# A change to a kernel

A Trainium2 kernel in Tile for eight cores. Each change is traced through the code before it is run; then its result is given, and at the end why.

## The inputs

From the reference program:

~~~python
kernel_name = 'mk_seq_preln_d1_jaxref_r8_b6d8a0'
~~~

The reference program's inputs, by name, type and shape, before any split over the cores:

~~~text
L0_attn_x: bfloat16 [16, 512, 128]
L0_attn_wq: bfloat16 [128, 128]
L0_attn_wk: bfloat16 [128, 128]
L0_attn_wv: bfloat16 [128, 128]
L0_attn_wo: bfloat16 [128, 128]
L0_ffn_wqkv: bfloat16 [2, 128, 1536]
L0_ffn_q_scale: bfloat16 [2, 64]
L0_ffn_k_scale: bfloat16 [2, 64]
L0_ffn_wo: bfloat16 [2, 512, 128]
L0_ffn_ln_g: bfloat16 [2, 128]
L0_ffn_ln_b: bfloat16 [2, 128]
L0_ffn_w1: bfloat16 [2, 128, 682]
L0_ffn_b1: bfloat16 [2, 682]
L0_ffn_w2: bfloat16 [2, 341, 128]
L0_ffn_b2: bfloat16 [2, 128]
~~~

## The kernel

This version passes the check below.

~~~python
import math
from contextlib import ExitStack
import numpy as np
import ml_dtypes
import concourse.tile as tile
from concourse import bass, mybir
BF = mybir.dt.bfloat16
F32 = mybir.dt.float32
I32 = mybir.dt.int32
ACTF = mybir.ActivationFunctionType
ALU = mybir.AluOpType
NB, S, D, HS = 2, 512, 128, 256
HID = 341
RG = [list(range(8))]
CH = ((0, 128), (128, 128), (256, 85))
def input_shard_spec():
    return {"L0_attn_x": (("core_a", "core_b", "hbm"), None, None)}
def _tables():
    bf = ml_dtypes.bfloat16
    c = {}
    c["ident"] = np.eye(128)
    c["cmat"] = np.eye(128) - 1.0 / 128
    c["inv128"] = np.full((128, 1), 1.0 / 128)
    sel = np.zeros((128, 2))
    sel[:64, 0] = 1
    sel[64:, 1] = 1
    c["sel"] = sel
    pos = np.arange(S)
    fr = 1.0 / 10000.0 ** (np.arange(0, 8, 2) / 8.0)
    ang = np.repeat(pos[:, None] * fr[None, :], 2, axis=-1)
    cos, sin = np.cos(ang).T, np.sin(ang).T
    kinds = {"q": "ABAB", "k": "AABB"}
    tabs = {}
    for nm, parts in kinds.items():
        perm = np.zeros((128, 4, 4, 4, 8))
        tab = np.zeros((4, 4, 8, S))
        for p, kind in enumerate(parts):
            for d in range(8):
                tab[:, p, d] = cos[d] if kind == "A" else sin[d]
                for g in range(4):
                    for j in range(4):
                        base = (4 * g + j) * 8
                        if kind == "A":
                            perm[base + d, g, j, p, d] = 1.0
                        elif d % 2 == 0:
                            perm[base + d + 1, g, j, p, d] = -1.0
                        else:
                            perm[base + d - 1, g, j, p, d] = 1.0
        c["perm" + nm] = perm.reshape(128, 512)
        tabs[nm] = tab.reshape(128, S)
    c["tabq"], c["tabk"] = tabs["q"], tabs["k"]
    half = np.arange(0, 64, 2)
    inv = 1.0 / 10000.0 ** (half / 64.0)
    f = pos[:, None] * inv[None, :]
    base = (half + 0.4 * 64) / (1.4 * 64)
    scale = base[None, :] ** ((pos - S // 2) / 32.0)[:, None]
    def dup(a):
        a = np.concatenate([a, a], axis=1).T
        return np.concatenate([a, a], axis=0)
    rot = np.zeros((128, 128))
    for h in range(2):
        for d in range(32):
            rot[h * 64 + d + 32, h * 64 + d] = -1.0
            rot[h * 64 + d, h * 64 + d + 32] = 1.0
    c["rot"] = rot
    esel = np.zeros((128, 8, 128))
    for i in range(8):
        for h in range(2):
            esel[2 * i + h, i, 64 * h:64 * h + 64] = 1
    c["esel"] = esel.reshape(128, -1)
    c["cq"], c["ck"] = dup(np.cos(f) * scale), dup(np.cos(f) / scale)
    c["sq"], c["sk"] = dup(np.sin(f) * scale), dup(np.sin(f) / scale)
    return {k: np.ascontiguousarray(v.astype(np.float32).astype(bf)) for k, v in c.items()}
def kernel(tc, ins, outs):
    nc = tc.nc
    out = outs[0]
    P = 128
    tabs = _tables()
    names = list(tabs)
    off = {}
    o = 0
    for n in names:
        off[n] = o
        o += tabs[n].shape[1]
    packed = np.concatenate([tabs[n] for n in names], axis=1)
    cst_d = nc.inline_tensor(packed, name="cst_pack")
    with ExitStack() as es:
        cp = es.enter_context(tc.sbuf_pool(name="consts", bufs=1))
        wk = es.enter_context(tc.sbuf_pool(name="work", bufs=2))
        fw = es.enter_context(tc.sbuf_pool(name="fw", bufs=2))
        a1p = es.enter_context(tc.sbuf_pool(name="a1p", bufs=2))
        sm = es.enter_context(tc.sbuf_pool(name="sm", bufs=4))
        ps_s = es.enter_context(tc.psum_pool(name="ps_s", bufs=2))
        ps_m = es.enter_context(tc.psum_pool(name="ps_m", bufs=3))
        ps_a = es.enter_context(tc.psum_pool(name="ps_a", bufs=1))
        def pm(shape=(P, 512), dt=F32):
            return ps_m.tile(list(shape), dt, name="pm", tag="pm")
        def psc(shape=(P, 2, 512)):
            return ps_s.tile(list(shape), F32, name="sc", tag="sc")
        x_sb = cp.tile([P, NB, 4, D], BF, name="x_sb")
        xin = ins["L0_attn_x"].rearrange("b (t p) d -> p b t d", p=P)
        C = {}
        grp = (("ident", "cmat", "inv128", "sel"), ("permq", "permk"), ("tabq", "tabk"), ("rot", "esel"), ("cq", "ck", "sq", "sk"))
        hold = (cp, fw, cp, cp, fw)
        def cload(eng, gi):
            a = off[grp[gi][0]]
            e = off[grp[gi][-1]] + tabs[grp[gi][-1]].shape[1]
            kw = {} if hold[gi] is cp else {"tag": "qkA", "bufs": 3}
            t = hold[gi].tile([P, e - a], BF, name=f"cst{gi}", **kw)
            for n in grp[gi]:
                C[n] = t[:, off[n] - a:off[n] - a + tabs[n].shape[1]]
            eng.dma_start(out=t[:], in_=cst_d[:, a:e])
            return t
        w1a = cp.tile([P, 4, D], BF, name="w1a")
        nc.sync.dma_start(out=x_sb[:, 0], in_=xin[:, 0])
        cload(nc.scalar, 0)
        for i, n in enumerate(("wq", "wk")):
            nc.sync.dma_start(out=w1a[:, i, :], in_=ins["L0_attn_" + n][:, :])
        cload(nc.scalar, 1)
        for i, n in enumerate(("wv", "wo")):
            nc.sync.dma_start(out=w1a[:, 2 + i, :], in_=ins["L0_attn_" + n][:, :])
        tab1 = cload(nc.scalar, 2)
        nc.sync.dma_start(out=x_sb[:, 1], in_=xin[:, 1])
        rows = cp.tile([20, P], BF, name="rows")
        nc.gpsimd.memset(rows[:], 0.0)
        for i, (n, a, e, c) in enumerate((("q_scale", 0, 64, 0), ("q_scale", 0, 64, 64), ("k_scale", 0, 64, 0), ("k_scale", 0, 64, 64),
                                          ("ln_g", 0, P, 0), ("ln_b", 0, P, 0))):
            k = (0, 0, 1, 1, 2, 3)[i]
            nc.sync.dma_start(out=rows[2 * k:2 * k + 2, c:c + e - a], in_=ins["L0_ffn_" + n][:, a:e])
        for part in range(2):
            for i, (a, n) in enumerate(CH):
                k = 4 + 3 * part + i
                nc.sync.dma_start(out=rows[2 * k:2 * k + 2, 0:n], in_=ins["L0_ffn_b1"][:, part * HID + a:part * HID + a + n])
        wqkv = cp.tile([P, 2, 1536], BF, name="wqkv")
        w1r = cp.tile([P, 2, 2 * HID], BF, name="w1r")
        wo2 = cp.tile([P, 2, 4, D], BF, name="wo2")
        w2 = cp.tile([P, 2, 3, D], BF, name="w2")
        nc.sync.dma_start(out=wqkv[:, 0], in_=ins["L0_ffn_wqkv"][0])
        cload(nc.sync, 3)
        cload(nc.sync, 4)
        nc.sync.dma_start(out=wo2[:].rearrange("p l g n -> p (l g) n"), in_=ins["L0_ffn_wo"].rearrange("l (g p) n -> p (l g) n", p=P))
        nc.sync.dma_start(out=w1r[:], in_=ins["L0_ffn_w1"].rearrange("l d n -> d l n"))
        nc.gpsimd.memset(w2[:, :, 2, :], 0.0)
        for l in range(2):
            nc.sync.dma_start(out=w2[:, l, 0:2, :], in_=ins["L0_ffn_w2"][l, 0:256, :].rearrange("(g p) n -> p g n", p=P))
        nc.sync.dma_start(out=w2[0:85, :, 2, :], in_=ins["L0_ffn_w2"][:, 256:341, :].rearrange("l p n -> p l n"))
        nc.sync.dma_start(out=w2[96:97, :, 2, :], in_=ins["L0_ffn_b2"][:, :].unsqueeze(0))
        nc.sync.dma_start(out=wqkv[:, 1], in_=ins["L0_ffn_wqkv"][1])
        one = cp.tile([1, 1], BF, name="one")
        nc.vector.memset(one[:], 1.0)
        eps5 = cp.tile([P, 1], F32, name="eps5")
        nc.vector.memset(eps5[:], 1e-5)
        x1T = [cp.tile([P, NB, HS], F32, name=f"x1T{h}") for h in range(2)]
        xfT = [cp.tile([P, NB, HS], F32, name=f"xfT{h}") for h in range(2)]
        kTs, vos, ves, rnTs = {}, {}, {}, {}
        for b in range(NB):
            rnTs[b] = cp.tile([P, HS], BF, name=f"rnT{b}")
            nc.gpsimd.memset(rnTs[b][:], 0.0)
            for l in range(2):
                kTs[b, l] = cp.tile([P, 4, 64 + S], BF, name=f"kT{b}{l}")
                nc.gpsimd.memset(kTs[b, l][:, :, 0:64], 0.0)
                vos[b, l] = cp.tile([P, 4, 8, 65], BF, name=f"vo{b}{l}")
                nc.gpsimd.memset(vos[b, l][:, :, :, 64:65], 1.0)
                ves[b, l] = cp.tile([P, 4, 8, 65], BF, name=f"ve{b}{l}")
                nc.gpsimd.memset(ves[b, l][0:64, 0, :, :], 0.0)
        hids = []
        for h in range(2):
            hid = cp.tile([P, 3, S], BF, name=f"hid{h}")
            nc.gpsimd.memset(hid[64:128, 2, :], 0.0)
            nc.gpsimd.memset(hid[96:97, 2, :], 1.0)
            hids.append(hid)
        carry = [cp.tile([P, NB, 1], BF, name=f"carry{s}") for s in range(4)]
        id32 = cp.tile([P, P], F32, name="id32")
        nc.gpsimd.tensor_copy(id32[:], C["ident"])
        wT = {}
        for i, n in enumerate(("q", "k")):
            pt = pm()
            nc.tensor.matmul(pt[:], lhsT=w1a[:, i, :], rhs=C["perm" + n], start=True, stop=True)
            wT[n] = cp.tile([P, 512], BF, name="wT" + n)
            nc.vector.tensor_copy(wT[n][:], pt[:])
        wvo = cp.tile([P, 2, D], BF, name="wvo")
        pt = pm((P, 2, D))
        for i in range(2):
            nc.tensor.matmul(pt[:, i, :], lhsT=w1a[:, 2 + i, :], rhs=C["ident"], start=True, stop=True)
        nc.vector.tensor_copy(wvo[:], pt[:])
        def group(*gens):
            gens = list(gens)
            while gens:
                for g in list(gens):
                    try:
                        next(g)
                    except StopIteration:
                        gens.remove(g)
        EXPSET = "natural_log_exp_and_others"
        def rsq(dst, src, eps, n):
            ln = sm.tile([P, n], F32, name="ln")
            nc.scalar.activation(ln[:], src, ACTF.Ln, bias=eps)
            nc.scalar.activation(dst, ln[:], ACTF.Exp, scale=-0.5)
        A1 = {}
        def proj1(b):
            xs = x_sb[:, b]
            st = sm.tile([P, 4, 6], F32, name="st")
            mv = sm.tile([P, 4, 2], F32, name="mv")
            for t in range(4):
                nc.vector.bn_stats(out=st[:, t, :], in_=xs[:, t, :])
            for t in range(4):
                nc.vector.bn_aggr(out=mv[:, t, :], in_=st[:, t, :])
            rs = sm.tile([P, 4], F32, name="rs")
            yield 2.5, 0.0
            rsq(rs[:], mv[:, :, 1], eps5[:], 4)
            xn = a1p.tile([P, 4, D], BF, name="xn")
            for t in range(4):
                nc.vector.tensor_scalar(xn[:, t, :], xs[:, t, :], mv[:, t, 0:1], rs[:, t:t + 1],
                                        op0=ALU.subtract, op1=ALU.mult)
            pt = pm(dt=BF)
            for t in range(4):
                nc.tensor.transpose(pt[:, t * P:(t + 1) * P], xn[:, t, :], C["ident"])
            xnT = a1p.tile([P, S], BF, name="xnT")
            nc.vector.tensor_copy(xnT[:], pt[:])
            v = cp.tile([P, 4, 16, 9], BF, name=f"v{b}")
            nc.gpsimd.memset(v[:, :, :, 8:9], 1.0)
            qk = cp.tile([P, 4, 2, S], BF, name=f"qk{b}")
            A1[b] = (qk, v)
            yield 0.5, 0.3
            def qkp(g):
                pt = psc()
                for i, n in enumerate(("q", "k")):
                    nc.tensor.matmul(pt[:, i, :], lhsT=wT[n][:, g * P:(g + 1) * P], rhs=xnT[:], start=True, stop=True)
                nc.vector.tensor_tensor(qk[:, g], pt[:], tab1[:].rearrange("p (a s) -> p a s", a=2),
                                        op=ALU.mult)
            qkp(0)
            pv = pm((P, 4, D))
            for t in range(4):
                nc.tensor.matmul(pv[:, t, :], lhsT=xnT[:, t * P:(t + 1) * P], rhs=wvo[:, 0, :], start=True, stop=True)
            nc.vector.tensor_copy(v[:, :, :, 0:8], pv[:].rearrange("p t (h d) -> p t h d", d=8))
            yield 0.2, 0.0
            for g in range(1, 4):
                qkp(g)
                yield 0.4, 0.0
        def attn1(b, h):
            qk, v = A1[b]
            av = ps_a.tile([P, 2, 16, 9], F32, name="av", tag="pa")
            units = (((0, 256), (1, 128)),) if h == 0 else (((0, 256), (1, 256)), ((2, 256), (3, 128)))
            def avs(g, js, where):
                for i, j in enumerate(js):
                    hd = 4 * g + j
                    for q2 in range(2):
                        qt = 2 * h + q2
                        for kt in range(qt + 1):
                            pr, pi, w = where[kt]
                            c0 = w - HS + q2 * P
                            nc.tensor.matmul(av[:, q2, hd, :], lhsT=pr[:, i, pi + c0:pi + c0 + P], rhs=v[:, kt, hd, :],
                                             start=(kt == 0), stop=(kt == qt))
            pend = []
            for g in range(4):
                for jp in range(2):
                    js = (2 * jp, 2 * jp + 1)
                    where = {}
                    for parts in units:
                        sc = psc()
                        tot = sum(w for _, w in parts)
                        pr = a1p.tile([P, 2, 512], BF, name="pr", bufs=5)
                        o = 0
                        offs = {}
                        for kt, w in parts:
                            for i, j in enumerate(js):
                                r = slice(32 * j, 32 * j + 32)
                                nc.tensor.matmul(sc[:, i, o:o + w], lhsT=qk[r, g, 1, kt * P:(kt + 1) * P],
                                                 rhs=qk[r, g, 0, (h + 1) * HS - w:(h + 1) * HS], start=True, stop=True)
                            where[kt] = (pr, o, w)
                            offs[kt] = o
                            o += w
                        nc.scalar.activation(pr[:, :, 0:tot], sc[:, :, 0:tot], ACTF.Exp, scale=1.0 / math.sqrt(8.0))
                        for kt, w in parts:
                            if kt >= 2 * h:
                                dg = pr[:, :, offs[kt]:offs[kt] + P]
                                nc.gpsimd.affine_select(out=dg, in_=dg, pattern=[[0, 2], [1, P]], compare_op=ALU.is_ge,
                                                        fill=0.0, base=0, channel_multiplier=-1)
                        yield 0.0, tot * 2 / 1200 + 0.05
                    pend.append((g, js, where))
                    if len(pend) > 1:
                        avs(*pend.pop(0))
            for p in pend:
                avs(*p)
            rl = sm.tile([P, 2, 16], F32, name="rl")
            merged = a1p.tile([P, 2, 16, 8], BF, name="merged")
            nc.vector.reciprocal(rl[:], av[:, :, :, 8])
            nc.vector.tensor_tensor(merged[:], av[:, :, :, 0:8], rl[:].unsqueeze(3).to_broadcast([P, 2, 16, 8]), op=ALU.mult)
            pt = pm((P, HS), BF)
            for t in range(2):
                nc.tensor.transpose(pt[:, t * P:(t + 1) * P], merged[:, t].rearrange("p h d -> p (h d)"), C["ident"])
            mT = a1p.tile([P, HS], BF, name="mT")
            nc.vector.tensor_copy(mT[:], pt[:])
            py = pm((P, HS))
            nc.tensor.matmul(py[:], lhsT=wvo[:, 1, :], rhs=mT[:], start=True, stop=False)
            for t in range(2):
                nc.tensor.matmul(py[:, t * P:(t + 1) * P], lhsT=x_sb[:, b, 2 * h + t, :], rhs=C["ident"], start=False, stop=(t == 1))
            nc.vector.tensor_copy(x1T[h][:, b, :], py[:])
            yield 3.5, 0.0
        def lnT(src, dst):
            hc = pm((P, NB, HS))
            nc.tensor.matmul(hc[:], lhsT=C["cmat"], rhs=src, start=True, stop=True)
            hs = wk.tile([P, S], BF, name="hs")
            yield 0.8, 0.0
            nc.scalar.activation(hs[:], hc[:].rearrange("p b t -> p (b t)"), ACTF.Square)
            vr = pm((P, 4))
            for t in range(4):
                nc.tensor.matmul(vr[:, t:t + 1], lhsT=hs[:, t * P:(t + 1) * P], rhs=C["inv128"], start=True, stop=True)
            rb4 = sm.tile([P, 4], BF, name="rb4")
            yield 0.6, 0.5
            rsq(rb4[:], vr[:], eps5[:], 4)
            pb = pm((P, 4, P))
            for t in range(4):
                nc.tensor.matmul(pb[:, t, :], lhsT=rb4[:, t:t + 1].to_broadcast([P, P]), rhs=C["ident"], start=True, stop=True)
            rb = wk.tile([P, NB, HS], BF, name="rbm")
            yield 0.6, 0.3
            last_act[0] = nc.scalar.copy(rb[:], pb[:].rearrange("p (b t) q -> p b (t q)", b=NB))
            nc.vector.tensor_tensor(dst, hc[:], rb[:], op=ALU.mult)
            yield 1.0, 0.5
        HT = {}
        last_act = [None]
        fins = {}
        def ln2(h):
            x1b = wk.tile([P, NB, HS], BF, name="x1b", tag="hn")
            nc.vector.tensor_copy(x1b[:], x1T[h][:])
            yield from lnT(x1b[:], xfT[h][:])
            HT[h, 0] = to_h(h, 0)
            yield 0.8, 0.0
        lw = [None, None]
        cols = cp.tile([P, 20], F32, name="cols")
        lbs = cp.tile([P, 2], BF, name="lbs")
        b1c = cp.tile([P, 2, 6], F32, name="b1c")
        def prep(l):
            w = {}
            if l == 0:
                pc = pm((P, 20), BF)
                nc.tensor.transpose(pc[:], rows[:], C["ident"][0:20, 0:20])
                nc.vector.tensor_copy(cols[:], pc[:])
                nc.vector.tensor_copy(lbs[:], pc[:, 6:8])
                yield 0.5, 0.0
            col = cols[:].rearrange("p (k l) -> p l k", l=2)[:, l, :]
            pb = pm((P, 6))
            for part in range(2):
                for i, (a, n) in enumerate(CH):
                    ci = part * 3 + i
                    cs = part * HID + a
                    nc.tensor.matmul(pb[0:n, ci:ci + 1], lhsT=w1r[:, l, cs:cs + n], rhs=lbs[:, l:l + 1], start=True, stop=True)
            for ci in range(6):
                n = CH[ci % 3][1]
                nc.vector.tensor_tensor(b1c[0:n, l, ci:ci + 1], pb[0:n, ci:ci + 1], col[0:n, 4 + ci:5 + ci], op=ALU.add)
            yield 0.5, 0.0
            w["w1"] = cp.tile([P, 2 * HID], BF, name=f"w1g{l}")
            nc.gpsimd.tensor_scalar(w["w1"][:], w1r[:, l, :], col[:, 2:3], None, op0=ALU.mult)
            w["c"] = cp.tile([P, 2, S], BF, name=f"tc{l}")
            w["s"] = cp.tile([P, 2, S], BF, name=f"ts{l}")
            for n in ("c", "s"):
                for i, m in enumerate(("q", "k")):
                    nc.vector.tensor_scalar(w[n][:, i, :], C[n + m], col[:, i:i + 1], None, op0=ALU.mult)
            lw[l] = w
            yield 0.5, 0.0
        def to_h(h, s):
            hT = wk.tile([P, NB, HS + 2], BF, name=f"hT{h}")
            if h == 0:
                nc.gpsimd.memset(hT[64:128, :, 0:1], 0.0)
            else:
                nc.gpsimd.tensor_copy(hT[64:128, :, 0:1], carry[s][64:128])
            nc.vector.tensor_copy(hT[64:128, :, 1:HS + 1], xfT[h][64:128])
            nc.vector.tensor_copy(hT[0:64, :, 0:HS], xfT[h][0:64])
            if h == 0:
                nc.gpsimd.tensor_copy(carry[s][64:128], hT[64:128, :, HS:HS + 1])
            return hT
        def attn2(b, h, l):
            w = lw[l]
            hT = HT[h, l][:, b, 0:HS]
            kT, vo, ve, rnT = kTs[b, l], vos[b, l], ves[b, l], rnTs[b]
            hsl = slice(h * HS, (h + 1) * HS)
            qkA = fw.tile([P, 2, 2, 2, HS], BF, name="qkA", bufs=3)
            tq = fw.tile([P, 2, 2, 2, HS], BF, name="tq", bufs=3)
            ss = pm((P, 2, 16))
            t1s, t2s = [], []
            for gp in range(2):
                pt = psc((P, 2, 2, HS))
                for a in range(2):
                    for j in range(2):
                        c0 = a * 512 + (2 * gp + j) * P
                        nc.tensor.matmul(pt[:, a, j, :], lhsT=wqkv[:, l, c0:c0 + P], rhs=hT, start=True, stop=True)
                nc.scalar.copy(qkA[:, gp], pt[:])
                sqt = tq[:, gp]
                nc.vector.tensor_tensor(sqt, qkA[:, gp], qkA[:, gp], op=ALU.mult)
                for a in range(2):
                    for j in range(2):
                        for t in range(2):
                            ci = 8 * a + 4 * gp + 2 * j
                            nc.tensor.matmul(ss[:, t, ci:ci + 2], lhsT=sqt[:, a, j, t * P:(t + 1) * P], rhs=C["sel"], start=True, stop=True)
                yield 0.0, 0.95
            yb = sm.tile([P, 32], BF, name="yb")
            lnt = sm.tile([P, 32], F32, name="lnt")
            nc.vector.tensor_scalar(lnt[:], ss[:].rearrange("p t c -> p (t c)"), 1e-24, None, op0=ALU.max)
            for gp in range(2):
                t1 = tq[:, gp]
                nc.vector.tensor_tensor(t1, qkA[:, gp], w["c"][:, :, hsl].unsqueeze(2).to_broadcast([P, 2, 2, HS]), op=ALU.mult)
                t1s.append(t1)
            yield 1.6, 0.0
            rsq(yb[:], lnt[:], 0.0, 32)
            pr_ = pm((16, HS), BF)
            for t in range(2):
                nc.tensor.transpose(pr_[:, t * P:(t + 1) * P], yb[:, 16 * t:16 * t + 16], C["ident"])
            nc.vector.tensor_copy(rnT[0:16, :], pr_[:])
            for gp in range(2):
                t2 = qkA[:, gp]
                nc.vector.tensor_tensor(t2, qkA[:, gp], w["s"][:, :, hsl].unsqueeze(2).to_broadcast([P, 2, 2, HS]), op=ALU.mult)
                t2s.append(t2)
            yield 0.7, 0.35
            pvs = []
            for t in range(2):
                pv = pm()
                nc.tensor.matmul(pv[:], lhsT=hT[:, t * P:(t + 1) * P], rhs=wqkv[:, l, 1024:1536], start=True, stop=True)
                nc.vector.tensor_copy(vo[:, 2 * h + t, :, 0:64], pv[:].rearrange("p (h d) -> p h d", d=64))
            t0 = 2 * h
            nc.sync.dma_start(out=ve[64:128, t0:t0 + 2], in_=vo[0:64, t0:t0 + 2])
            if h == 0:
                nc.sync.dma_start(out=ve[0:64, 1:3], in_=vo[64:128, 0:2])
            else:
                nc.sync.dma_start(out=ve[0:64, 3:4], in_=vo[64:128, 2:3])
            qT = fw.tile([P, 4, HS], BF, name="qT")
            for gp in range(2):
                pb = psc((P, 2, 2, HS))
                for a in range(2):
                    for j in range(2):
                        i = 4 * a + 2 * gp + j
                        nc.tensor.matmul(pb[:, a, j, :], lhsT=C["esel"][:, i * P:(i + 1) * P], rhs=rnT[:], start=True, stop=True)
                rb = fw.tile([P, 2, 2, HS], BF, name="rb")
                nc.scalar.copy(rb[:], pb[:])
                for a in range(2):
                    pq = pm((P, 2, HS))
                    nc.tensor.matmul(pq[:], lhsT=C["ident"], rhs=t1s[gp][:, a], start=True, stop=False)
                    nc.tensor.matmul(pq[:], lhsT=C["rot"], rhs=t2s[gp][:, a], start=False, stop=True)
                    dst = qT[:, 2 * gp:2 * gp + 2, :] if a == 0 else kT[:, 2 * gp:2 * gp + 2, 64 + h * HS:64 + (h + 1) * HS]
                    nc.vector.tensor_tensor(dst, pq[:], rb[:, a], op=ALU.mult)
                yield (0.0 if gp == 0 else 1.5), 0.95
            on = fw.tile([P, 2, 8, 64], BF, name="on")
            for gp in range(2):
                sc = psc((P, 2, 2, 4, 64))
                for j in range(2):
                    g = 2 * gp + j
                    for w4 in range(4):
                        wd = 4 * h + w4
                        for i in range(2):
                            r = slice(64 * i, 64 * i + 64)
                            nc.tensor.matmul(sc[:, i, j, w4, :], lhsT=kT[r, g, 64 * wd:64 * wd + 128],
                                             rhs=qT[r, g, 64 * w4:64 * w4 + 64], start=True, stop=True)
                p2 = fw.tile([P, 2, 2, 4, 64], BF, name="p2")
                nc.scalar.activation(p2[:], sc[:], ACTF.Exp, scale=8.0)
                pf = p2[:].rearrange("p i j w q -> p (i j w) q")
                nc.gpsimd.affine_select(out=pf[0:64], in_=pf[0:64], pattern=[[0, 16], [-1, 64]], compare_op=ALU.is_ge,
                                        fill=0.0, base=0, channel_multiplier=1)
                nc.gpsimd.affine_select(out=pf[64:128], in_=pf[64:128], pattern=[[0, 16], [1, 64]], compare_op=ALU.is_ge,
                                        fill=0.0, base=0, channel_multiplier=-1)
                yield 0.0, 0.95
                for m2 in range(2):
                    m = 2 * h + m2
                    po = pm((P, 4, 65))
                    for j in range(2):
                        for i in range(2):
                            for par in range(2):
                                vv = (vo if par else ve)[:, m, 4 * gp + 2 * j + i, :]
                                nc.tensor.matmul(po[64 * par:64 * par + 64, 2 * j + i, :], lhsT=p2[:, i, j, 2 * m2 + par, :], rhs=vv,
                                                 start=True, stop=True)
                    rl = sm.tile([P, 4], F32, name="rl2")
                    nc.vector.reciprocal(rl[:], po[:, :, 64])
                    nc.vector.tensor_tensor(on[:, m2, 4 * gp:4 * gp + 4, :], po[:, :, 0:64],
                                            rl[:].unsqueeze(2).to_broadcast([P, 4, 64]), op=ALU.mult)
            yield 3.5, 0.0
            oT = fw.tile([P, 4, HS], BF, name="oT")
            pt = pm((P, 4, HS), BF)
            for g in range(4):
                for t in range(2):
                    nc.tensor.transpose(pt[:, g, t * P:(t + 1) * P], on[:, t, 2 * g:2 * g + 2, :].rearrange("p h d -> p (h d)"), C["ident"])
            nc.vector.tensor_copy(oT[:], pt[:])
            py = pm((P, HS))
            for g in range(4):
                nc.tensor.matmul(py[:], lhsT=wo2[:, l, g, :], rhs=oT[:, g, :], start=(g == 0), stop=(g == 3))
            nc.vector.tensor_tensor(xfT[h][:, b, :], py[:], xfT[h][:, b, :], op=ALU.add)
            yield 2.0, 0.0
        def mlp(h, l):
            w = lw[l]
            hid = hids[h]
            hT = to_h(h, 2 * l + 1)
            yield 0.8, 0.0
            hn_ = wk.tile([P, NB, HS], BF, name="hn")
            yield from lnT(hT[:, :, 0:HS], hn_[:])
            hn = hn_[:].rearrange("p b t -> p (b t)")
            if l == 1:
                xx = cp.tile([P, NB, HS], F32, name=f"xx{h}")
                nc.gpsimd.tensor_tensor(xx[:], xfT[h][:], x1T[h][:], op=ALU.add)
            with tc.issue_after(last_act[0].ins):
                nc.scalar.preload_act_table_set("gelu_and_others")
            gls = []
            for i, (a, n) in enumerate(CH):
                pg = pm()
                nc.tensor.matmul(pg[0:n, :], lhsT=w["w1"][:, HID + a:HID + a + n], rhs=hn, start=True, stop=True)
                gl = wk.tile([P, S], BF, name="gl", bufs=3)
                ga = nc.scalar.activation(gl[0:n, :], pg[0:n, :], ACTF.Gelu, bias=b1c[0:n, l, 3 + i:4 + i])
                gls.append(gl)
            with tc.issue_after(ga.ins):
                nc.scalar.preload_act_table_set(EXPSET)
            for i, (a, n) in enumerate(CH):
                gl = gls[i]
                pa = pm()
                nc.tensor.matmul(pa[0:n, :], lhsT=w["w1"][:, a:a + n], rhs=hn, start=True, stop=True)
                nc.vector.scalar_tensor_tensor(hid[0:n, i, :], pa[0:n, :], b1c[0:n, l, i:i + 1], gl[0:n, :], op0=ALU.add, op1=ALU.mult)
            yield 1.5, 4.0
            if l == 0:
                py = pm((P, NB, HS))
                for i, k in enumerate((128, 128, 97)):
                    nc.tensor.matmul(py[:], lhsT=w2[0:k, l, i, :], rhs=hid[0:k, i, :], start=(i == 0), stop=(i == 2))
                nc.vector.tensor_tensor(xfT[h][:], py[:], xfT[h][:], op=ALU.add)
                HT[h, 1] = to_h(h, 2)
                yield 1.5, 0.0
            else:
                py = pm((P, NB, 2, D))
                for b in range(NB):
                    for t in range(2):
                        c0 = b * HS
                        for i, k in enumerate((128, 128, 97)):
                            nc.tensor.matmul(py[:, b, t, :], lhsT=hid[0:k, i, c0 + t:c0 + HS:2], rhs=w2[0:k, l, i, :], start=(i == 0), stop=False)
                        nc.tensor.matmul(py[:, b, t, :], lhsT=xx[:, b, t::2], rhs=id32[:], start=False, stop=True)
                fin = cp.tile([P, NB, 2, D], BF, name=f"fin{h}")
                nc.vector.tensor_copy(fin[:], py[:])
                fins[h] = fin
                yield 0.5, 0.0
        ev = [nc.dram_tensor(f"every{h}", [8, P, NB * 2 * D], BF) for h in range(2)]
        def send(cc, h, sem):
            cc.remote_dma_broadcast_einops(ev[h][:, :, :], fins[h][:].rearrange("p b t d -> p (b t d)"), remote_sem=sem, repeat="R p f -> S R p f")
        nc.scalar.preload_act_table_set(EXPSET)
        group(proj1(0))
        group(attn1(0, 0))
        group(proj1(1))
        group(attn1(1, 0))
        group(prep(0), prep(1))
        group(ln2(0))
        group(attn2(0, 0, 0), attn2(1, 0, 0))
        group(mlp(0, 0))
        group(attn1(0, 1))
        group(attn1(1, 1))
        group(ln2(1))
        group(attn2(0, 0, 1), attn2(1, 0, 1))
        group(attn2(0, 1, 0), attn2(1, 1, 0))
        group(mlp(0, 1))
        with tc.collective(replica_groups=RG, shared_outs=[e[:, :, :] for e in ev], sems=2) as cc:
            send(cc, 0, cc.sems[0])
            group(mlp(1, 0))
            group(attn2(0, 1, 1), attn2(1, 1, 1))
            group(mlp(1, 1))
            send(cc, 1, cc.sems[1])
            for h in range(2):
                cc.wait_inc(cc.sems[h], 16, acquire=[ev[h][:, :, :]])
        for h in range(2):
            for b in range(NB):
                nc.sync.dma_start(out=out.rearrange("(r b) (h p t) d -> h b r p (t d)", b=NB, h=2, t=2)[h, b],
                                  in_=ev[h].rearrange("r p (b f) -> b r p f", b=NB)[b])
~~~

## The check

Each version is built for the chip and then run in the instruction-level simulator with its race detector on. The run must end, and the outputs must be finite and agree with the reference within bounds. A version can fail by a data race, a semaphore race, a deadlock, NaN or inf, wrong values, a read of memory that it has not written, or a refusal by the build. The simulator fills memory that was never written with NaN and refuses most reads of bytes that still belong to an earlier tile. Tile gives a tile its slot at its first write; tiles of one tag take their slots in the order in which the code first writes them, while other ready work may be reordered; a deadlock over slots is found when the kernel is built.

## Change 1, to the kernel above

~~~diff
--- before.py
+++ after.py
@@ -91,12 +91,12 @@
         a1p = es.enter_context(tc.sbuf_pool(name="a1p", bufs=2))
         sm = es.enter_context(tc.sbuf_pool(name="sm", bufs=4))
         ps_s = es.enter_context(tc.psum_pool(name="ps_s", bufs=2))
-        ps_m = es.enter_context(tc.psum_pool(name="ps_m", bufs=3))
+        ps_m = es.enter_context(tc.psum_pool(name="ps_m", bufs=5))
         ps_a = es.enter_context(tc.psum_pool(name="ps_a", bufs=1))
         def pm(shape=(P, 512), dt=F32):
             return ps_m.tile(list(shape), dt, name="pm", tag="pm")
-        def psc(shape=(P, 2, 512)):
-            return ps_s.tile(list(shape), F32, name="sc", tag="sc")
+        def ps1(shape=(P, 512), dt=F32):
+            return ps_s.tile(list(shape), dt, name="sa", tag="sa")
         x_sb = cp.tile([P, NB, 4, D], BF, name="x_sb")
         xin = ins["L0_attn_x"].rearrange("b (t p) d -> p b t d", p=P)
         C = {}
@@ -105,7 +105,7 @@
         def cload(eng, gi):
             a = off[grp[gi][0]]
             e = off[grp[gi][-1]] + tabs[grp[gi][-1]].shape[1]
-            kw = {} if hold[gi] is cp else {"tag": "qkA", "bufs": 3}
+            kw = {} if hold[gi] is cp else {"tag": "qkA", "bufs": 4}
             t = hold[gi].tile([P, e - a], BF, name=f"cst{gi}", **kw)
             for n in grp[gi]:
                 C[n] = t[:, off[n] - a:off[n] - a + tabs[n].shape[1]]
@@ -174,12 +174,12 @@
         nc.gpsimd.tensor_copy(id32[:], C["ident"])
         wT = {}
         for i, n in enumerate(("q", "k")):
-            pt = pm()
+            pt = ps1()
             nc.tensor.matmul(pt[:], lhsT=w1a[:, i, :], rhs=C["perm" + n], start=True, stop=True)
             wT[n] = cp.tile([P, 512], BF, name="wT" + n)
             nc.vector.tensor_copy(wT[n][:], pt[:])
         wvo = cp.tile([P, 2, D], BF, name="wvo")
-        pt = pm((P, 2, D))
+        pt = ps1((P, 2, D))
         for i in range(2):
             nc.tensor.matmul(pt[:, i, :], lhsT=w1a[:, 2 + i, :], rhs=C["ident"], start=True, stop=True)
         nc.vector.tensor_copy(wvo[:], pt[:])
@@ -212,7 +212,7 @@
             for t in range(4):
                 nc.vector.tensor_scalar(xn[:, t, :], xs[:, t, :], mv[:, t, 0:1], rs[:, t:t + 1],
                                         op0=ALU.subtract, op1=ALU.mult)
-            pt = pm(dt=BF)
+            pt = ps1(dt=BF)
             for t in range(4):
                 nc.tensor.transpose(pt[:, t * P:(t + 1) * P], xn[:, t, :], C["ident"])
             xnT = a1p.tile([P, S], BF, name="xnT")
@@ -223,13 +223,12 @@
             A1[b] = (qk, v)
             yield 0.5, 0.3
             def qkp(g):
-                pt = psc()
                 for i, n in enumerate(("q", "k")):
-                    nc.tensor.matmul(pt[:, i, :], lhsT=wT[n][:, g * P:(g + 1) * P], rhs=xnT[:], start=True, stop=True)
-                nc.vector.tensor_tensor(qk[:, g], pt[:], tab1[:].rearrange("p (a s) -> p a s", a=2),
-                                        op=ALU.mult)
+                    pt = ps1()
+                    nc.tensor.matmul(pt[:], lhsT=wT[n][:, g * P:(g + 1) * P], rhs=xnT[:], start=True, stop=True)
+                    nc.vector.tensor_tensor(qk[:, g, i], pt[:], C["tab" + n], op=ALU.mult)
             qkp(0)
-            pv = pm((P, 4, D))
+            pv = ps1((P, 4, D))
             for t in range(4):
                 nc.tensor.matmul(pv[:, t, :], lhsT=xnT[:, t * P:(t + 1) * P], rhs=wvo[:, 0, :], start=True, stop=True)
             nc.vector.tensor_copy(v[:, :, :, 0:8], pv[:].rearrange("p t (h d) -> p t h d", d=8))
@@ -240,7 +239,7 @@
         def attn1(b, h):
             qk, v = A1[b]
             av = ps_a.tile([P, 2, 16, 9], F32, name="av", tag="pa")
-            units = (((0, 256), (1, 128)),) if h == 0 else (((0, 256), (1, 256)), ((2, 256), (3, 128)))
+            units = ((0, 256), (1, 128)) if h == 0 else ((0, 256), (1, 256), (2, 256), (3, 128))
             def avs(g, js, where):
                 for i, j in enumerate(js):
                     hd = 4 * g + j
@@ -256,42 +255,35 @@
                 for jp in range(2):
                     js = (2 * jp, 2 * jp + 1)
                     where = {}
-                    for parts in units:
-                        sc = psc()
-                        tot = sum(w for _, w in parts)
-                        pr = a1p.tile([P, 2, 512], BF, name="pr", bufs=5)
-                        o = 0
-                        offs = {}
-                        for kt, w in parts:
-                            for i, j in enumerate(js):
-                                r = slice(32 * j, 32 * j + 32)
-                                nc.tensor.matmul(sc[:, i, o:o + w], lhsT=qk[r, g, 1, kt * P:(kt + 1) * P],
-                                                 rhs=qk[r, g, 0, (h + 1) * HS - w:(h + 1) * HS], start=True, stop=True)
-                            where[kt] = (pr, o, w)
-                            offs[kt] = o
-                            o += w
-                        nc.scalar.activation(pr[:, :, 0:tot], sc[:, :, 0:tot], ACTF.Exp, scale=1.0 / math.sqrt(8.0))
-                        for kt, w in parts:
-                            if kt >= 2 * h:
-                                dg = pr[:, :, offs[kt]:offs[kt] + P]
-                                nc.gpsimd.affine_select(out=dg, in_=dg, pattern=[[0, 2], [1, P]], compare_op=ALU.is_ge,
-                                                        fill=0.0, base=0, channel_multiplier=-1)
-                        yield 0.0, tot * 2 / 1200 + 0.05
+                    for kt, w in units:
+                        sc = ps1((P, 2, HS))
+                        pr = a1p.tile([P, 2, HS], BF, name="pr", bufs=10)
+                        for i, j in enumerate(js):
+                            r = slice(32 * j, 32 * j + 32)
+                            nc.tensor.matmul(sc[:, i, 0:w], lhsT=qk[r, g, 1, kt * P:(kt + 1) * P],
+                                             rhs=qk[r, g, 0, (h + 1) * HS - w:(h + 1) * HS], start=True, stop=True)
+                        where[kt] = (pr, 0, w)
+                        nc.scalar.activation(pr[:, :, 0:w], sc[:, :, 0:w], ACTF.Exp, scale=1.0 / math.sqrt(8.0))
+                        if kt >= 2 * h:
+                            dg = pr[:, :, 0:P]
+                            nc.gpsimd.affine_select(out=dg, in_=dg, pattern=[[0, 2], [1, P]], compare_op=ALU.is_ge,
+                                                    fill=0.0, base=0, channel_multiplier=-1)
+                        yield
                     pend.append((g, js, where))
                     if len(pend) > 1:
                         avs(*pend.pop(0))
             for p in pend:
                 avs(*p)
-            rl = sm.tile([P, 2, 16], F32, name="rl")
+            rl = sm.tile([P, 2, 16], F32, name="rla")
             merged = a1p.tile([P, 2, 16, 8], BF, name="merged")
             nc.vector.reciprocal(rl[:], av[:, :, :, 8])
             nc.vector.tensor_tensor(merged[:], av[:, :, :, 0:8], rl[:].unsqueeze(3).to_broadcast([P, 2, 16, 8]), op=ALU.mult)
-            pt = pm((P, HS), BF)
+            pt = ps1((P, HS), BF)
             for t in range(2):
                 nc.tensor.transpose(pt[:, t * P:(t + 1) * P], merged[:, t].rearrange("p h d -> p (h d)"), C["ident"])
             mT = a1p.tile([P, HS], BF, name="mT")
             nc.vector.tensor_copy(mT[:], pt[:])
-            py = pm((P, HS))
+            py = ps1((P, HS))
             nc.tensor.matmul(py[:], lhsT=wvo[:, 1, :], rhs=mT[:], start=True, stop=False)
             for t in range(2):
                 nc.tensor.matmul(py[:, t * P:(t + 1) * P], lhsT=x_sb[:, b, 2 * h + t, :], rhs=C["ident"], start=False, stop=(t == 1))
@@ -321,7 +313,7 @@
         last_act = [None]
         fins = {}
         def ln2(h):
-            x1b = wk.tile([P, NB, HS], BF, name="x1b", tag="hn")
+            x1b = wk.tile([P, NB, HS], BF, name="x1b")
             nc.vector.tensor_copy(x1b[:], x1T[h][:])
             yield from lnT(x1b[:], xfT[h][:])
             HT[h, 0] = to_h(h, 0)
@@ -374,17 +366,17 @@
             hT = HT[h, l][:, b, 0:HS]
             kT, vo, ve, rnT = kTs[b, l], vos[b, l], ves[b, l], rnTs[b]
             hsl = slice(h * HS, (h + 1) * HS)
-            qkA = fw.tile([P, 2, 2, 2, HS], BF, name="qkA", bufs=3)
-            tq = fw.tile([P, 2, 2, 2, HS], BF, name="tq", bufs=3)
+            qkA = fw.tile([P, 2, 2, 2, HS], BF, name="qkA", bufs=4)
+            tq = fw.tile([P, 2, 2, 2, HS], BF, name="tq", bufs=4)
             ss = pm((P, 2, 16))
             t1s, t2s = [], []
             for gp in range(2):
-                pt = psc((P, 2, 2, HS))
                 for a in range(2):
+                    pt = pm((P, 2, HS))
                     for j in range(2):
                         c0 = a * 512 + (2 * gp + j) * P
-                        nc.tensor.matmul(pt[:, a, j, :], lhsT=wqkv[:, l, c0:c0 + P], rhs=hT, start=True, stop=True)
-                nc.scalar.copy(qkA[:, gp], pt[:])
+                        nc.tensor.matmul(pt[:, j, :], lhsT=wqkv[:, l, c0:c0 + P], rhs=hT, start=True, stop=True)
+                    nc.scalar.copy(qkA[:, gp, a], pt[:])
                 sqt = tq[:, gp]
                 nc.vector.tensor_tensor(sqt, qkA[:, gp], qkA[:, gp], op=ALU.mult)
                 for a in range(2):
@@ -424,14 +416,13 @@
                 nc.sync.dma_start(out=ve[0:64, 3:4], in_=vo[64:128, 2:3])
             qT = fw.tile([P, 4, HS], BF, name="qT")
             for gp in range(2):
-                pb = psc((P, 2, 2, HS))
+                rb = fw.tile([P, 2, 2, HS], BF, name="rb")
                 for a in range(2):
+                    pb = pm((P, 2, HS))
                     for j in range(2):
                         i = 4 * a + 2 * gp + j
-                        nc.tensor.matmul(pb[:, a, j, :], lhsT=C["esel"][:, i * P:(i + 1) * P], rhs=rnT[:], start=True, stop=True)
-                rb = fw.tile([P, 2, 2, HS], BF, name="rb")
-                nc.scalar.copy(rb[:], pb[:])
-                for a in range(2):
+                        nc.tensor.matmul(pb[:, j, :], lhsT=C["esel"][:, i * P:(i + 1) * P], rhs=rnT[:], start=True, stop=True)
+                    nc.scalar.copy(rb[:, a], pb[:])
                     pq = pm((P, 2, HS))
                     nc.tensor.matmul(pq[:], lhsT=C["ident"], rhs=t1s[gp][:, a], start=True, stop=False)
                     nc.tensor.matmul(pq[:], lhsT=C["rot"], rhs=t2s[gp][:, a], start=False, stop=True)
@@ -440,17 +431,17 @@
                 yield (0.0 if gp == 0 else 1.5), 0.95
             on = fw.tile([P, 2, 8, 64], BF, name="on")
             for gp in range(2):
-                sc = psc((P, 2, 2, 4, 64))
+                p2 = fw.tile([P, 2, 2, 4, 64], BF, name="p2")
                 for j in range(2):
+                    sc = pm((P, 2, 4, 64))
                     g = 2 * gp + j
                     for w4 in range(4):
                         wd = 4 * h + w4
                         for i in range(2):
                             r = slice(64 * i, 64 * i + 64)
-                            nc.tensor.matmul(sc[:, i, j, w4, :], lhsT=kT[r, g, 64 * wd:64 * wd + 128],
+                            nc.tensor.matmul(sc[:, i, w4, :], lhsT=kT[r, g, 64 * wd:64 * wd + 128],
                                              rhs=qT[r, g, 64 * w4:64 * w4 + 64], start=True, stop=True)
-                p2 = fw.tile([P, 2, 2, 4, 64], BF, name="p2")
-                nc.scalar.activation(p2[:], sc[:], ACTF.Exp, scale=8.0)
+                    nc.scalar.activation(p2[:, j], sc[:], ACTF.Exp, scale=8.0)
                 pf = p2[:].rearrange("p i j w q -> p (i j w) q")
                 nc.gpsimd.affine_select(out=pf[0:64], in_=pf[0:64], pattern=[[0, 16], [-1, 64]], compare_op=ALU.is_ge,
                                         fill=0.0, base=0, channel_multiplier=1)
@@ -464,7 +455,7 @@
                         for i in range(2):
                             for par in range(2):
                                 vv = (vo if par else ve)[:, m, 4 * gp + 2 * j + i, :]
-                                nc.tensor.matmul(po[64 * par:64 * par + 64, 2 * j + i, :], lhsT=p2[:, i, j, 2 * m2 + par, :], rhs=vv,
+                                nc.tensor.matmul(po[64 * par:64 * par + 64, 2 * j + i, :], lhsT=p2[:, j, i, 2 * m2 + par, :], rhs=vv,
                                                  start=True, stop=True)
                     rl = sm.tile([P, 4], F32, name="rl2")
                     nc.vector.reciprocal(rl[:], po[:, :, 64])
@@ -491,7 +482,7 @@
             yield from lnT(hT[:, :, 0:HS], hn_[:])
             hn = hn_[:].rearrange("p b t -> p (b t)")
             if l == 1:
-                xx = cp.tile([P, NB, HS], F32, name=f"xx{h}")
+                xx = x1T[h]
                 nc.gpsimd.tensor_tensor(xx[:], xfT[h][:], x1T[h][:], op=ALU.add)
             with tc.issue_after(last_act[0].ins):
                 nc.scalar.preload_act_table_set("gelu_and_others")
@@ -544,8 +535,7 @@
         group(attn1(0, 1))
         group(attn1(1, 1))
         group(ln2(1))
-        group(attn2(0, 0, 1), attn2(1, 0, 1))
-        group(attn2(0, 1, 0), attn2(1, 1, 0))
+        group(attn2(0, 0, 1), attn2(1, 0, 1), attn2(0, 1, 0), attn2(1, 1, 0))
         group(mlp(0, 1))
         with tc.collective(replica_groups=RG, shared_outs=[e[:, :, :] for e in ev], sems=2) as cc:
             send(cc, 0, cc.sems[0])
~~~

### Trace

1. Hunks in order.
- PSUM pools: `ps_m` bufs 3→5; `psc` (two-bank tag "sc") becomes `ps1` (tag "sa").
- `cload`: tag "qkA" bufs 3→4.
- Setup and `proj1`: `pm()` becomes `ps1()`; `qkp` works in halves, with tables `C["tab"+n]`.
- `attn1`: one key tile per unit, `pr` [P,2,256] with bufs=10, bare `yield`, tag "rla".
- `ln2`: `x1b` leaves tag "hn".
- `attn2`: `qkA`, `tq` bufs 4; projection, `pb` and `sc` become one-bank `pm` tiles; `p2` axes 1 and 2 swap meaning.
- `mlp`: `xx = x1T[h]`.
- Schedule: two groups of two `attn2` merge into one group of four.

2. PSUM banks. Before, "sc" is 2×512×4 = 4096 bytes, two banks, ×2 = 4, plus 3 and 1: 8. Now "sa" takes 2, "pm" 5, "pa" 1: 8. The Trainium skill's PSUM page gives 8 banks of 2 KiB. `ps1((P, 2, HS))` is 2048 bytes and `pm((P, 2, 4, 64))` is 2048 bytes, so each tile fits one bank. No call to `psc` remains. Closed.

3. SBUF: does it still fit? Bytes per partition, padded to 32.
- `cp`: x_sb 2048, cst0/2/3 4896, w1a 1024, rows 256, wqkv 6144, w1r 2752, wo2 2048, w2 1536, one and eps5 64, x1T and xfT 8192, rnT 1024, kT 18432, vo 16640, ve 16640, hid 6144, id32 512, carry 128, wT 2048, wvo 512, v 2304, qk 16384, cols/lbs/b1c 192, w1g 2752, tc/ts 8192, fin 2048. Sum 122912.
- `wk`: hs, rbm, x1b, hn 8192; hT 4×1056 = 4224; gl 3072. Sum 15488.
- `fw`: qkA 16384, tq 16384, and qT, rb, on, p2, oT at 4096 each. Sum 53248.
- `a1p`: xn 2048, xnT 2048, pr 10240, merged 1024, mT 1024. Sum 16384.
- `sm`: 672×4 = 2688.

Total 210720, against about 208 KiB = 212992 in the skill's SBUF page. About 2 KiB is left, so the printed tiles fit.

4. `qkp`: `C["tabq"]` is a [P,512] slice of `tab1`, loaded by `cload(nc.scalar, 2)`; `qk[:, g, i]` is [P,512]. VectorE has one PSUM input. Each `pt` is released after its multiply, so two slots rotate. Closed.

5. `attn1`, h=1: units (0,256),(1,256),(2,256),(3,128). Are ten `pr` enough? `pend` holds one earlier entry (4 tiles) while the current one writes 4 more; 8 ≤ 10. For kt=3, `avs` has w=128, q2=1: c0 = 128−256+128 = 0, inside the written 128 columns. For kt=2, w=256: c0 = 0 or 128. The causal mask covers columns 0:128 for kt=2 and kt=3, the diagonals. `merged` and `rla` change nothing else. Correct.

6. `p2` swap: `activation(p2[:, j], sc[:])` writes [P, i, w4, q]; the reader is `p2[:, j, i, 2 * m2 + par, :]`. The mask merges all 16 groups without regard to their order. Consistent.

7. `xx = x1T[h]`: GpSimd adds in place, element by element, on SBUF. Later readers are only the `id32` matmuls that want the sum. The last earlier reader of `x1T[h]` is `ln2(h)`. Closed.

8. Group of four. Name A = (0,0,1), B = (1,0,1), C' = (0,1,0), D' = (1,1,0). `group` advances A, B, C', D' one yield each. Turns of `attn2`: 1 and 2 projection; 3 `lnt` and t1; 4 `rnT` write and t2; 5 `pv`, `pb`/`pq` for gp=0; 6 the same for gp=1; 7 scores gp=0; 8 `po` gp=0 and scores gp=1; then the tail.
Turns 1–2: four `ss` hold four of five `pm` banks until `lnt` in turn 3. One bank rotates for `pt`, each freed by its scalar copy. The first phase can move. `qkA` and `tq` hold 4 tiles in 4 slots. Closed.

9. `rnT`: `rnTs[b]` is per batch, so A and C' share `rnTs[0]`. In turn 4 A runs `nc.vector.tensor_copy(rnT[0:16, :], pr_[:])`, then C' runs the same line on the same bytes. Only in turn 5 does A read `rhs=rnT[:]`. Tile orders accesses in traced order, so A reads the norms of half 1, layer 0. B and D' do likewise on `rnTs[1]`. In the old groups the two members had different b. If the program ran, q and k of A and B would be normalised with another half's norms: wrong values.

10. Does it get that far? `qT = fw.tile([P, 4, HS], BF, name="qT")` has the pool's bufs=2 still. Turn 5 first writes: A takes slot 0, B slot 1, C' needs A's or B's slot. A's `qT` is read last in turn 8, by the gp=1 scores `rhs=qT[r, g, ...]` with g = 2, 3. Reordering might bring those forward, so the question is what they need.

11. `rb` also has two slots. First-write order in turns 5–6: A gp0, B gp0, C' gp0, D' gp0, A gp1. A's and B's gp0 tiles are freed by their own `nc.vector.tensor_tensor(dst, pq[:], rb[:, a], op=ALU.mult)`. C' and D' then fill both slots. Their a=0 multiply has dst = `qT[...]` of C' and D', which has no slot until A's or B's `qT` is released. So neither `rb` can be released. A's gp=1 `rb` therefore has no slot, and A's `qT[:, 2:4]` is never written. A's gp=1 scores need that half; their completion is what frees A's `qT`. B's gp=1 `rb` comes after A's, so B gives no way out. The cycle: `qT`(C') → release of `qT`(A) → A's gp=1 scores → `rb`(A, gp1) → release of `rb`(C' or D') → `qT`(C' or D').

12. Can another order avoid it? Tiles of one tag are first written in code order, so A's gp=1 `rb` cannot overtake those of C' and D'. A second cycle stands by itself in "pm": C's gp=0 score tile is first written in turn 7, before A's gp=1 score tile in turn 8; that first write needs `qT`(C'), which needs A's gp=1 scores. Larger `rb` alone would still leave this one. The raised counts, `qkA` and `tq` at 4, do not touch `qT`.

13. The earlier pair `attn2(0, 0, 0), attn2(1, 0, 0)` has two `qT` in two slots and two `rb`, each freed within its turn, so it proceeds.

14. Ranking: the slot cycle through `qT` and `rb` holds on every allowed schedule and is met at the build, before any value exists. The overwritten `rnT` is a real second fault that would show as wrong values only if the kernel ran. Space is tight but fits. The forecast is a deadlock over slots.

Verdict before the run: it deadlocks (chance of passing: 2 in 100).

### Result

The version deadlocked.

~~~text
concourse.bass_interp.DeadlockException: Deadlock detected!
Tile qT_2107 (needed by I-2116, InstTensorTensor from kernel.py::430) is waiting for a slot of tag 'qT' (without tag= or offset=, a tile's tag is its name) of pool 'fw' (bufs=2); all of that tag's slots are held by qT_2055, qT_2081.
Tile rb_2151 (needed by I-2155, InstTensorCopy from kernel.py::425) is waiting for a slot of tag 'rb' (without tag= or offset=, a tile's tag is its name) of pool 'fw' (bufs=2); all of that tag's slots are held by rb_2108, rb_2134.
Tile pm_2164 (needed by I-2165, InstMatmult from kernel.py::427) is waiting for a slot of tag 'pm' (without tag= or offset=, a tile's tag is its name) of pool 'ps_m' (bufs=5); all of that tag's slots are held by pm_2113, pm_2139, pm_2152, pm_2156, pm_2160.
If the tiles on a line above must be live at the same time, raise bufs= for their tag or give some of them another tag.
Core 0, ins I-2142, InstTensorTensor from kernel.py::430 deadlocked waiting for instruction I-2116, InstTensorTensor from kernel.py::430 to start in instruction I-2142
Core 0, ins I-2159, InstTensorTensor from kernel.py::430 deadlocked waiting for instruction I-2155, InstTensorCopy from kernel.py::425 to complete in instruction I-2159
Core 0, ins I-2166, InstMatmult from kernel.py::428 deadlocked waiting for instruction I-2165, InstMatmult from kernel.py::427 to start in instruction I-2166
Core 0, ins I-2167, InstTensorTensor from kernel.py::430 deadlocked waiting for instruction I-2163, InstTensorCopy from kernel.py::425 to complete in instruction I-2167
Core 0, ins I-2167, InstTensorTensor from kernel.py::430 deadlocked waiting for instruction I-2166, InstMatmult from kernel.py::428 to complete in instruction I-2167
Core 0, ins I-2170, InstMatmult from kernel.py::424 deadlocked waiting for instruction I-2165, InstMatmult from kernel.py::427 to start in instruction I-2170
[cut]
~~~

## Trying a fix

Step 11 found it: `qT_2107` is C', `qT_2055` and `qT_2081` are A and B, and `rb_2151` waits on `rb_2108` and `rb_2134`. Four `qT` slots are needed; `on` has the same shortage at its first writes, and step 9's `rnT` needs one tile per half. Idle tags supply space.

~~~diff
--- before.py
+++ after.py
@@ -155,6 +155,7 @@
         kTs, vos, ves, rnTs = {}, {}, {}, {}
         for b in range(NB):
-            rnTs[b] = cp.tile([P, HS], BF, name=f"rnT{b}")
-            nc.gpsimd.memset(rnTs[b][:], 0.0)
+            for h in range(2):
+                rnTs[b, h] = cp.tile([P, HS], BF, name=f"rnT{b}{h}")
+                nc.gpsimd.memset(rnTs[b, h][:], 0.0)
             for l in range(2):
                 kTs[b, l] = cp.tile([P, 4, 64 + S], BF, name=f"kT{b}{l}")
@@ -365,5 +366,5 @@
             w = lw[l]
             hT = HT[h, l][:, b, 0:HS]
-            kT, vo, ve, rnT = kTs[b, l], vos[b, l], ves[b, l], rnTs[b]
+            kT, vo, ve, rnT = kTs[b, l], vos[b, l], ves[b, l], rnTs[b, h]
             hsl = slice(h * HS, (h + 1) * HS)
             qkA = fw.tile([P, 2, 2, 2, HS], BF, name="qkA", bufs=4)
@@ -415,5 +416,5 @@
             else:
                 nc.sync.dma_start(out=ve[0:64, 3:4], in_=vo[64:128, 2:3])
-            qT = fw.tile([P, 4, HS], BF, name="qT")
+            qT = fw.tile([P, 4, HS], BF, name="qT", bufs=4)
             for gp in range(2):
                 rb = fw.tile([P, 2, 2, HS], BF, name="rb")
@@ -430,5 +431,5 @@
                     nc.vector.tensor_tensor(dst, pq[:], rb[:, a], op=ALU.mult)
                 yield (0.0 if gp == 0 else 1.5), 0.95
-            on = fw.tile([P, 2, 8, 64], BF, name="on")
+            on = fw.tile([P, 2, 8, 64], BF, name="on", tag="tq", bufs=4)
             for gp in range(2):
                 p2 = fw.tile([P, 2, 2, 4, 64], BF, name="p2")
@@ -463,5 +464,5 @@
                                             rl[:].unsqueeze(2).to_broadcast([P, 4, 64]), op=ALU.mult)
             yield 3.5, 0.0
-            oT = fw.tile([P, 4, HS], BF, name="oT")
+            oT = fw.tile([P, 4, HS], BF, name="oT", tag="qT", bufs=4)
             pt = pm((P, 4, HS), BF)
             for g in range(4):
~~~

Each of four members now owns `qT`, `on` and `rnT`; `rb` drains within its turn. `oT` follows the last `qT` read and `on` the last `tq` read. `fw` shrinks by 4096 bytes and `rnT` adds 1024, so 207648 fit. With two `p2` slots, waiting score tiles hold four `pm` banks and `po` rotates through the fifth. The risk is that tight PSUM chain and a value fault the deadlock hid. Chance of passing: 84 in 100.

The patched version failed with a data race.

~~~text
concourse.bass_interp.WorkerRaceCondition: Worker process crashed during simulation: 1 (exit code 1), 2 (exit code 1), 3 (exit code 1), 5 (exit code 1), 6 (exit code 1), 7 (exit code 1), 8 (exit code 1)
Worker 1 raised bass_rust.PsumBankConflict: PSUM bank conflict (core 0): PE WRITE(sa_292) and the earlier PE WRITE(sa_292) both use PSUM bank 1, partitions 0-31, and nothing orders them: the earlier instruction is PE instruction #44 and engine PE is only synchronized with PE instructions through #40. PSUM collision: two Tensor Engine matmuls from different row tiles (stationary operands at SBUF partitions 0 and 32, tiling mode 32x128) write the same PSUM bank quadrant (partitions 0-127 and 0-127) without ordering. The PE array runs different row tiles of one tiling mode concurrently; on trn2 t [cut]
[cut]
~~~

### A second try, on top of the first

The run passed the build, so the slot deadlock is gone and a fault it hid shows. Worker 1's message names two writes to `sa_292`, in PSUM bank 1, from row tiles at partitions 0 and 32; the earlier is PE instruction #44, and PE is only synchronized with PE instructions through #40. In `attn1`, `r = slice(32 * j, 32 * j + 32)` gives heads i=0 and i=1 different row tiles. The old `sc[:, i]` gave each 512 fp32 values, a whole bank. Change 1's `ps1((P, 2, HS))` puts both heads in one, and queue order does not keep row tiles apart. `attn2` has the same slip: `sc = pm((P, 2, 4, 64))` joins the tiles at 0 and 64. Each one-bank tile must hold one row tile: one head with two key tiles, and one i with both j.

~~~diff
--- before.py
+++ after.py
@@ -241,5 +241,5 @@
             qk, v = A1[b]
             av = ps_a.tile([P, 2, 16, 9], F32, name="av", tag="pa")
-            units = ((0, 256), (1, 128)) if h == 0 else ((0, 256), (1, 256), (2, 256), (3, 128))
+            units = (((0, 256), (1, 128)),) if h == 0 else (((0, 256), (1, 256)), ((2, 256), (3, 128)))
             def avs(g, js, where):
                 for i, j in enumerate(js):
@@ -248,7 +248,7 @@
                         qt = 2 * h + q2
                         for kt in range(qt + 1):
-                            pr, pi, w = where[kt]
+                            pr, pi, w = where[i, kt]
                             c0 = w - HS + q2 * P
-                            nc.tensor.matmul(av[:, q2, hd, :], lhsT=pr[:, i, pi + c0:pi + c0 + P], rhs=v[:, kt, hd, :],
+                            nc.tensor.matmul(av[:, q2, hd, :], lhsT=pr[:, pi + c0:pi + c0 + P], rhs=v[:, kt, hd, :],
                                              start=(kt == 0), stop=(kt == qt))
             pend = []
@@ -257,18 +257,21 @@
                     js = (2 * jp, 2 * jp + 1)
                     where = {}
-                    for kt, w in units:
-                        sc = ps1((P, 2, HS))
-                        pr = a1p.tile([P, 2, HS], BF, name="pr", bufs=10)
+                    for parts in units:
+                        tot = sum(w for _, w in parts)
                         for i, j in enumerate(js):
                             r = slice(32 * j, 32 * j + 32)
-                            nc.tensor.matmul(sc[:, i, 0:w], lhsT=qk[r, g, 1, kt * P:(kt + 1) * P],
-                                             rhs=qk[r, g, 0, (h + 1) * HS - w:(h + 1) * HS], start=True, stop=True)
-                        where[kt] = (pr, 0, w)
-                        nc.scalar.activation(pr[:, :, 0:w], sc[:, :, 0:w], ACTF.Exp, scale=1.0 / math.sqrt(8.0))
-                        if kt >= 2 * h:
-                            dg = pr[:, :, 0:P]
-                            nc.gpsimd.affine_select(out=dg, in_=dg, pattern=[[0, 2], [1, P]], compare_op=ALU.is_ge,
-                                                    fill=0.0, base=0, channel_multiplier=-1)
-                        yield
+                            sc = ps1()
+                            pr = a1p.tile([P, 2 * HS], BF, name="pr", bufs=10)
+                            for ki, (kt, w) in enumerate(parts):
+                                o = ki * HS
+                                nc.tensor.matmul(sc[:, o:o + w], lhsT=qk[r, g, 1, kt * P:(kt + 1) * P],
+                                                 rhs=qk[r, g, 0, (h + 1) * HS - w:(h + 1) * HS], start=True, stop=True)
+                                where[i, kt] = (pr, o, w)
+                            nc.scalar.activation(pr[:, 0:tot], sc[:, 0:tot], ACTF.Exp, scale=1.0 / math.sqrt(8.0))
+                            if parts[0][0] >= 2 * h:
+                                dg = pr[:].rearrange("p (k s) -> p k s", k=2)[:, :, 0:P]
+                                nc.gpsimd.affine_select(out=dg, in_=dg, pattern=[[0, 2], [1, P]], compare_op=ALU.is_ge,
+                                                        fill=0.0, base=0, channel_multiplier=-1)
+                            yield
                     pend.append((g, js, where))
                     if len(pend) > 1:
@@ -434,14 +437,14 @@
             for gp in range(2):
                 p2 = fw.tile([P, 2, 2, 4, 64], BF, name="p2")
-                for j in range(2):
+                for i in range(2):
                     sc = pm((P, 2, 4, 64))
-                    g = 2 * gp + j
-                    for w4 in range(4):
-                        wd = 4 * h + w4
-                        for i in range(2):
-                            r = slice(64 * i, 64 * i + 64)
-                            nc.tensor.matmul(sc[:, i, w4, :], lhsT=kT[r, g, 64 * wd:64 * wd + 128],
+                    r = slice(64 * i, 64 * i + 64)
+                    for j in range(2):
+                        g = 2 * gp + j
+                        for w4 in range(4):
+                            wd = 4 * h + w4
+                            nc.tensor.matmul(sc[:, j, w4, :], lhsT=kT[r, g, 64 * wd:64 * wd + 128],
                                              rhs=qT[r, g, 64 * w4:64 * w4 + 64], start=True, stop=True)
-                    nc.scalar.activation(p2[:, j], sc[:], ACTF.Exp, scale=8.0)
+                    nc.scalar.activation(p2[:, i], sc[:], ACTF.Exp, scale=8.0)
                 pf = p2[:].rearrange("p i j w q -> p (i j w) q")
                 nc.gpsimd.affine_select(out=pf[0:64], in_=pf[0:64], pattern=[[0, 16], [-1, 64]], compare_op=ALU.is_ge,
@@ -457,5 +460,5 @@
                             for par in range(2):
                                 vv = (vo if par else ve)[:, m, 4 * gp + 2 * j + i, :]
-                                nc.tensor.matmul(po[64 * par:64 * par + 64, 2 * j + i, :], lhsT=p2[:, j, i, 2 * m2 + par, :], rhs=vv,
+                                nc.tensor.matmul(po[64 * par:64 * par + 64, 2 * j + i, :], lhsT=p2[:, i, j, 2 * m2 + par, :], rhs=vv,
                                                  start=True, stop=True)
                     rl = sm.tile([P, 4], F32, name="rl2")
~~~

Every score tile now receives writes from one row tile, and reuse of its bank waits for the scalar read. Tile sizes and counts stay: at most eight `pr` tiles live among ten, two score banks per `attn2` turn. The 256 and 128 widths sit contiguously, so `tot` = 384 reads only written columns, and both diagonals start at 0 and 256. The remaining risk is an index slip or a collision elsewhere; the other matmuls use full-height row tiles. Chance of passing: 86 in 100.

The patched version passed the check.

The run confirms the two tries together: the patched version passes, though it was not run on a chip. It cures the slot cycle and the bank conflict. It gives up one key tile per unit in `attn1`, the new `p2` axes and separate slots for `on` and `oT`. The `rnT`, `on` and `attn2` score hunks were not tested alone. "full-height row tiles" is false of the `rows` transpose, which takes 20 partitions; it is the only write to its `pc` tile, so no second row tile meets it there.

## Why change 1 failed

Within a tag, first writes follow code order and a tile waits while earlier ones hold all its slots; the section on the check states this. A tag with fewer slots than tiles wanted at once deadlocks when the release of every held slot itself depends on a tile that is still waiting for one of them, as `qT` and `rb` did here. The passing version keeps `rb` and `p2` at two slots for four members, because their holders can finish. In the first kernel, groups of two protected these lines.

The runs showed a second fault, with its own rule: two matmuls from different row tiles may not write one PSUM bank at the same time, as the Trainium skill's PSUM page says, and software must order them. Tile adds nothing beyond queue order there. The first kernel was safe because each row tile of a score product had a bank to itself.

On a chip. The build stops while the instructions are being ordered, so no program exists and nothing reaches a chip.

The trace in hindsight. The deciding step is 11, confirmed by the `qT` and `rb` lines of the first message. The `pm` line is not the cycle of step 12, which set score tiles against each other; that one was not run alone.

Step 5, "Correct.", is false: its `attn1` score tile is the one that the first try's run refused. Step 6 closed only the index swap and missed the same slip in the `attn2` score tile, which no message names.

Step 9's overwrite of `rnT` is real by the code, but no run showed its wrong values. The patched version lacks it, with one `rnT` for each batch and half. Step 14 ranked that as the second fault and left out the bank conflict.

To carry over. When more generators are interleaved in one group, count for every pool tag how many tiles are live at once across the members against its bufs. Where the slots are fewer, check that each holder can finish without a tile that waits. Look too for buffers that two members share. When a two-bank PSUM tile is cut to one bank, check which row tiles of the PE write that bank.
